# A change to a kernel

A Trainium2 kernel in Tile for eight cores. Each change is traced through the code before it is run; then its result is given, and at the end why.

## The inputs

From the reference program:

~~~python
kernel_name = 'mk_hybrid_d1_jaxref_r8_9d45ff'
~~~

The reference program's inputs, by name, type and shape, before any split over the cores:

~~~text
L0_attn_a_x: bfloat16 [8, 256, 128]
L0_attn_a_norm_scale: bfloat16 [128]
L0_attn_a_in_w: bfloat16 [128, 512]
L0_attn_a_in_b: bfloat16 [512]
L0_attn_a_conv_w: bfloat16 [4, 256]
L0_attn_a_conv_b: bfloat16 [256]
L0_attn_a_xproj_w: bfloat16 [256, 96]
L0_attn_a_dt_w: bfloat16 [64, 256]
L0_attn_a_dt_b: bfloat16 [256]
L0_attn_a_A_log: bfloat16 [256, 16]
L0_attn_a_D: bfloat16 [256]
L0_attn_a_out_w: bfloat16 [256, 128]
L0_attn_a_out_b: bfloat16 [128]
L0_attn_b_W_uv: bfloat16 [128, 640]
L0_attn_b_b_uv: bfloat16 [640]
L0_attn_b_gamma: bfloat16 [2, 128]
L0_attn_b_beta: bfloat16 [2, 128]
L0_attn_b_W_out: bfloat16 [256, 128]
L0_attn_b_b_out: bfloat16 [128]
L0_ffn_router_w: bfloat16 [128, 8]
L0_ffn_w_gate: bfloat16 [8, 128, 352]
L0_ffn_w_up: bfloat16 [8, 128, 352]
L0_ffn_w_down: bfloat16 [8, 352, 128]
~~~

## The kernel

This version passes the check below.

~~~python
import concourse.bass as bass
import concourse.tile as tile
from concourse import mybir
F32 = mybir.dt.float32
BF = mybir.dt.bfloat16
ACT = mybir.ActivationFunctionType
ALU = mybir.AluOpType
P = 128
T = 256
H = 128
I = 256
N = 16
R = 64
K = 4
E = 8
INTER = 352
NT = E * INTER // P
SILU_SET = "silu_and_others"
EXP_SET = "natural_log_exp_and_others"
def input_shard_spec():
    return {"L0_attn_a_x": (("core_a", "core_b", "hbm"), None, None)}
def mixed_tiles():
    res = []
    for e in range(1, E):
        if (e * INTER) % P:
            res.append(((e * INTER) // P, e, (e * INTER) % P))
    return res
class Moe:
    def __init__(self, net, tag, src, dtype):
        self.net, self.tag, self.src = net, tag, src
        self.res = net.t([P, H], dtype, "res_" + tag)
        self.dW = net.t([P, E, P], BF, "dW_" + tag)
        self.xs = net.t([P, E, P], BF, "xs_" + tag)
        self.hd = net.t([P, NT, P], BF, "hid_" + tag)
        self.sg = net.t([P, NT, P], BF, "sg_" + tag)
        self.po, self.pu = None, {}
    def norm(self):
        net, nc, tag = self.net, self.net.nc, self.tag
        self.mv, self.rs = net.stats(self.src[:], tag)
        self.xc = net.t([P, H], F32, "xc_" + tag)
        nc.vector.tensor_scalar(out=self.xc[:], in0=self.src[:], scalar1=self.mv[:, 0:1], scalar2=None, op0=ALU.subtract)
    def evac(self, eng, out, in_):
        if eng is self.net.nc.scalar:
            self.net.act(out, in_, ACT.Copy)
        else:
            eng.tensor_copy(out=out, in_=in_)
    def route(self, eng):
        net = self.net
        xcT = net.t([P, P], F32, "xcT_" + self.tag)
        pt = net.bank("T")
        net.mm(pt[:, :P], self.xc[:], net.identf[:], True, True)
        self.evac(eng, xcT[:], pt[:, :P])
        self.pr = net.bank("ACC")
        net.mm(self.pr[:, :E], xcT[:], net.routerf[:], True, True)
    def scale(self):
        net = self.net
        self.xn = net.t([P, H], BF, "xn_" + self.tag)
        net.nc.vector.tensor_scalar(out=self.xn[:], in0=self.xc[:], scalar1=self.rs[:], scalar2=None, op0=ALU.mult)
    def transpose(self, eng):
        net = self.net
        self.xT = net.t([P, P], BF, "xT_" + self.tag)
        pt = net.bank("T")
        net.mm(pt[:, :P], self.xn[:], net.ident[:], True, True)
        self.evac(eng, self.xT[:], pt[:, :P])
    def top2(self):
        net, nc, tag, pr = self.net, self.net.nc, self.tag, self.pr
        top = net.t([P, 8], F32, "top" + tag)
        nmid = net.t([P, 1], F32, "nmid" + tag)
        self.d = net.t([P, E], F32, "d" + tag)
        self.sel = net.t([P, E], F32, "sel" + tag)
        nc.vector.max(out=top[:], in_=pr[:, :E])
        nc.vector.tensor_scalar(out=nmid[:], in0=top[:, 0:1], scalar1=top[:, 1:2], scalar2=0.5, op0=ALU.add, op1=ALU.mult)
        nc.vector.tensor_scalar(out=self.d[:], in0=pr[:, :E], scalar1=nmid[:], scalar2=None, op0=ALU.subtract)
        nc.vector.tensor_scalar(out=self.sel[:], in0=pr[:, :E], scalar1=top[:, 1:2], scalar2=0.5, op0=ALU.is_ge, op1=ALU.mult)
        net.act(self.d[:], self.d[:], ACT.Tanh, scale=self.rs[:])
    def weights(self):
        net = self.net
        self.we = net.t([P, E], F32, "we" + self.tag)
        net.nc.vector.scalar_tensor_tensor(out=self.we[:], in0=self.d[:], scalar=1.0, in1=self.sel[:], op0=ALU.add, op1=ALU.mult)
    def spread(self):
        for e in range(0, E, 4):
            self.net.diag(self.dW[:, e : e + 4], self.we[:, e : e + 4], 4)
    def experts(self, k):
        net, es = self.net, slice(4 * k, 4 * k + 4)
        pxs = net.bank("T")
        net.mm(pxs[:], self.xn[:], self.dW[:, es].rearrange("p e t -> p (e t)"), True, True)
        net.act(self.xs[:, es].rearrange("p e t -> p (e t)"), pxs[:], ACT.Copy)
    def gate(self, k):
        net, w = self.net, min(4, NT - 4 * k)
        wgf = net.wg[:].rearrange("p e i -> p (e i)")
        pg = net.bank("A")
        for q in range(w):
            net.mm(pg[:, q * P : (q + 1) * P], wgf[:, (4 * k + q) * P : (4 * k + q + 1) * P], self.xT[:], True, True)
        net.act(self.sg[:, 4 * k : 4 * k + w].rearrange("p g t -> p (g t)"), pg[:, : w * P], ACT.Silu)
    def up(self, k):
        net, w = self.net, min(4, NT - 4 * k)
        wuf = net.wu[:].rearrange("p e i -> p (e i)")
        pu = self.pu[k] = net.bank("B")
        for q in range(w):
            gg = 4 * k + q
            o = pu[:, q * P : (q + 1) * P]
            if gg in net.mixed:
                e, _, z = net.mixed[gg]
                net.mm(o, net.wuz[:, z, 0], self.xs[:, e - 1], True, False)
                net.mm(o, net.wuz[:, z, 1], self.xs[:, e], False, True)
            else:
                net.mm(o, wuf[:, gg * P : (gg + 1) * P], self.xs[:, gg * P // INTER], True, True)
    def hid(self, k):
        w = min(4, NT - 4 * k)
        gs = slice(4 * k, 4 * k + w)
        self.net.nc.vector.tensor_tensor(out=self.hd[:, gs].rearrange("p g t -> p (g t)"), in0=self.pu.pop(k)[:, : w * P],
                                         in1=self.sg[:, gs].rearrange("p g t -> p (g t)"), op=ALU.mult)
    def down(self, k):
        net = self.net
        if k == 0:
            self.po = net.bank("ACC")
        for g in range(4 * k, min(4 * k + 4, NT)):
            net.mm(self.po[:, :H], self.hd[:, g], net.wd[:, g], g == 0, g == NT - 1)
    def finish(self):
        self.net.nc.vector.tensor_tensor(out=self.res[:], in0=self.po[:, :H], in1=self.src[:], op=ALU.add)
class Gau:
    def __init__(self, net, s, src):
        self.net, self.s, self.src = net, s, src
        self.tag, self.ts = f"g{s}", slice(s * P, (s + 1) * P)
    def norm(self):
        self.mv, self.rs = self.net.stats(self.src[:], self.tag)
    def scale(self):
        net = self.net
        self.xn = net.t([P, H], BF, "xn_" + self.tag)
        net.nc.vector.tensor_scalar(out=self.xn[:], in0=self.src[:], scalar1=self.mv[:, 0:1], scalar2=self.rs[:],
                                    op0=ALU.subtract, op1=ALU.mult)
    transpose, evac = Moe.transpose, Moe.evac
    def qk(self):
        net, nc, g = self.net, self.net.nc, self.net.gbf
        base = net.t([P, P], BF, "base" + self.tag)
        pb = net.bank("T")
        net.mm(pb[:, :P], net.buv[:, 512:640], net.ones[:, :P], True, False)
        net.mm(pb[:, :P], net.wuv[:, 512:640], self.xT[:], False, True)
        net.act(base[:], pb[:, :P], ACT.Silu)
        nc.vector.tensor_scalar(out=net.kT[:, self.ts], in0=base[:], scalar1=g[:, 1:2], scalar2=g[:, 3:4], op0=ALU.mult, op1=ALU.add)
        nc.vector.tensor_scalar(out=net.qT[:, self.ts], in0=base[:], scalar1=g[:, 0:1], scalar2=g[:, 2:3], op0=ALU.mult, op1=ALU.add)
    def vu(self):
        net = self.net
        pv = net.bank("T")
        net.mm(pv[:, :256], net.ones[:, :P], net.buv[:, 256:512], True, False)
        net.mm(pv[:, :256], self.xT[:], net.wuv[:, 256:512], False, True)
        net.act(net.v[:, self.s], pv[:, :256], ACT.Silu)
        pu = net.bank("T")
        for c in range(2):
            cs = slice(c * P, (c + 1) * P)
            net.mm(pu[:, cs], net.buv[:, cs], net.ones[:, :P], True, False)
            net.mm(pu[:, cs], net.wuv[:, cs], self.xT[:], False, True)
        net.act(net.u[:, :, self.ts], pu[:, :T].rearrange("p (c t) -> p c t", c=2), ACT.Silu)
class Attn:
    def __init__(self, net, s, g):
        self.net, self.s, self.src, self.ts = net, s, g.src, g.ts
        self.res = net.t([P, H], F32, f"x3_{s}")
    def scores(self):
        net, nc = self.net, self.net.nc
        psc = net.bank("B")
        for j in range(2):
            net.mm(psc[:, j * P : (j + 1) * P], net.kT[:, j * P : (j + 1) * P], net.qT[:, self.ts], True, True)
        rl = net.t([P, 2 * P], BF, f"rl{self.s}")
        self.sq = net.t([P, 2, P], BF, f"sq{self.s}")
        if self.s == 0:
            nc.vector.tensor_scalar(out=rl[:], in0=psc[:, :T], scalar1=0.0, scalar2=None, op0=ALU.max)
        else:
            net.act(rl[:], psc[:, :T], ACT.Relu)
        nc.vector.tensor_tensor(out=self.sq[:].rearrange("p j n -> p (j n)"), in0=rl[:], in1=rl[:], op=ALU.mult)
    def apply(self):
        net = self.net
        pa = net.bank("A")
        for c in range(2):
            for j in range(2):
                net.mm(pa[:, c * P : (c + 1) * P], net.v[:, j, c * P : (c + 1) * P], self.sq[:, j], j == 0, j == 1)
        self.ua = net.t([P, 2, P], BF, f"ua{self.s}")
        net.nc.vector.tensor_tensor(out=self.ua[:], in0=pa[:, :T].rearrange("p (c t) -> p c t", c=2),
                                    in1=net.u[:, :, self.ts], op=ALU.mult)
    def out(self):
        net = self.net
        po = net.bank("ACC")
        net.mm(po[:, :H], net.ones[:, :P], net.b_out[:], True, False)
        for c in range(2):
            net.mm(po[:, :H], self.ua[:, c], net.w_out[:, c], False, c == 1)
        net.nc.vector.tensor_tensor(out=self.res[:], in0=po[:, :H], in1=self.src[:], op=ALU.add)
class Net:
    def __init__(self, tc, ins, out, sb, pools):
        self.tc, self.nc, self.ins, self.out = tc, tc.nc, ins, out
        self.sb, self.pools = sb, pools
    def t(self, shape, dtype, name, **kw):
        return self.sb.tile(shape, dtype, name=name, **kw)
    def bank(self, tag):
        return self.pools[tag].tile([P, 512], F32, name="ps_" + tag)
    def mm(self, out, lhsT, rhs, start, stop):
        return self.nc.tensor.matmul(out, lhsT=lhsT, rhs=rhs, start=start, stop=stop)
    def act(self, out, in_, func, **kw):
        return self.nc.scalar.activation(out=out, in_=in_, func=func, **kw)
    def diag(self, out, col, n):
        self.nc.gpsimd.affine_select(out=out, in_=col.unsqueeze(2).broadcast_to([P, n, P]), pattern=[[0, n], [-1, P]],
                                     base=0, channel_multiplier=1, compare_op=ALU.is_equal, fill=0.0)
    def consts(self):
        nc = self.nc
        warm = self.t([P, 512], BF, "warm")
        nc.vector.memset(warm[:], 1.0)
        self.mhalf = self.t([P, 1], F32, "mhalf")
        nc.vector.memset(self.mhalf[:], -0.5)
        self.ones = self.t([1, T], BF, "ones")
        nc.vector.memset(self.ones[:], 1.0)
        self.xT = self.t([P, K - 1 + T], BF, "xT")
        nc.vector.memset(self.xT[:, : K - 1], 0.0)
        self.b5 = self.t([K + 1, I], BF, "b5")
        nc.vector.memset(self.b5[:], 1.0)
        self.aall = self.t([P, 4, 4, 4, P], F32, "aall")
        nc.vector.memset(self.aall[:].rearrange("p a b c t -> p (a b c) t")[:, :, 0:1], 0.0)
        self.ident = self.t([P, P], BF, "ident")
        nc.gpsimd.memset(self.ident[:], 1.0)
        nc.gpsimd.affine_select(out=self.ident[:], in_=self.ident[:], pattern=[[-1, P]], base=0,
                                channel_multiplier=1, compare_op=ALU.is_equal, fill=0.0)
        self.identf = self.t([P, P], F32, "identf")
        nc.gpsimd.tensor_copy(out=self.identf[:], in_=self.ident[:])
        self.mask = self.t([K + 1, T], BF, "mask")
        nc.gpsimd.memset(self.mask[:], 1.0)
        nc.gpsimd.affine_select(out=self.mask[:], in_=self.mask[:], pattern=[[1, T]], base=1 - K,
                                channel_multiplier=1, compare_op=ALU.is_ge, fill=0.0)
        wb = self.bank("B")
        for _ in range(10):
            self.mm(wb[:], warm[:, :P], warm[:], True, True)
    def loads(self):
        nc, i, t = self.nc, self.ins, self.t
        sp, aq, pq = nc.sync, nc.scalar, nc.gpsimd
        row = lambda ap: ap.rearrange("(o i) -> o i", o=1)
        self.x = [t([P, H], BF, f"x{s}") for s in range(2)]
        self.in_w = t([P, 2 * I], BF, "in_w")
        self.convw_bc = t([P, K, I], BF, "convw_bc")
        self.alog = t([P, 2, N], BF, "alog")
        self.xproj = t([P, 2, R + 2 * N], BF, "xproj")
        self.dt_w = t([R, I], BF, "dt_w")
        self.nscale = t([P, 1], BF, "nscale")
        self.c5 = t([K + 1, I], BF, "c5")
        self.dt_b = t([1, I], BF, "dt_b")
        self.dcol = t([P, 2], BF, "dcol")
        self.in_bg = t([1, I], BF, "in_bg")
        sp.dma_start(out=self.x[0][:], in_=i["L0_attn_a_x"][0, 0:P, :])
        aq.dma_start(out=self.in_w[:, :I], in_=i["L0_attn_a_in_w"][:, :I])
        sp.dma_start(out=self.x[1][:], in_=i["L0_attn_a_x"][0, P:T, :])
        aq.dma_start(out=self.convw_bc[:], in_=i["L0_attn_a_conv_w"][:, :].partition_broadcast(P))
        sp.dma_start(out=self.alog[:], in_=i["L0_attn_a_A_log"][:, :].rearrange("(c p) n -> p c n", p=P))
        pq.dma_start(out=self.nscale[:], in_=i["L0_attn_a_norm_scale"][:].rearrange("(p o) -> p o", o=1))
        sp.dma_start(out=self.xproj[:], in_=i["L0_attn_a_xproj_w"][:, :].rearrange("(c p) r -> p c r", p=P))
        sp.dma_start(out=self.dt_w[:], in_=i["L0_attn_a_dt_w"][:, :])
        sp.dma_start(out=self.c5[:K], in_=i["L0_attn_a_conv_w"][:, :])
        sp.dma_start(out=self.b5[:K], in_=i["L0_attn_a_in_b"][:I].partition_broadcast(K))
        sp.dma_start(out=self.c5[K:], in_=row(i["L0_attn_a_conv_b"][:]))
        sp.dma_start(out=self.dt_b[:], in_=row(i["L0_attn_a_dt_b"][:]))
        sp.dma_start(out=self.in_w[:, I:], in_=i["L0_attn_a_in_w"][:, I:])
        sp.dma_start(out=self.in_bg[:], in_=row(i["L0_attn_a_in_b"][I:]))
        sp.dma_start(out=self.dcol[:], in_=i["L0_attn_a_D"][:].rearrange("(c p) -> p c", p=P))
    def late_loads(self):
        nc, i, t = self.nc, self.ins, self.t
        sp = nc.sync
        row = lambda ap: ap.rearrange("(o i) -> o i", o=1)
        self.out_w = t([P, 2, H], BF, "out_w")
        sp.dma_start(out=self.out_w[:], in_=i["L0_attn_a_out_w"][:, :].rearrange("(c p) h -> p c h", p=P))
        self.out_b = t([1, H], BF, "out_b")
        sp.dma_start(out=self.out_b[:], in_=row(i["L0_attn_a_out_b"][:]))
        self.router = t([P, E], BF, "router")
        sp.dma_start(out=self.router[:], in_=i["L0_ffn_router_w"][:, :])
        self.wg = t([P, E, INTER], BF, "wg")
        self.wu = t([P, E, INTER], BF, "wu")
        self.wd = t([P, NT, H], BF, "wd")
        h2 = E // 2
        for a in range(2):
            es = slice(a * h2, (a + 1) * h2)
            sp.dma_start(out=self.wg[:, es], in_=i["L0_ffn_w_gate"][es].rearrange("e h i -> h e i"))
            sp.dma_start(out=self.wu[:, es], in_=i["L0_ffn_w_up"][es].rearrange("e h i -> h e i"))
        sp.dma_start(out=self.wd[:], in_=i["L0_ffn_w_down"][:, :, :].flatten().rearrange("(n p h) -> p n h", p=P, h=H))
        self.wuv = t([P, 640], BF, "wuv")
        sp.dma_start(out=self.wuv[:], in_=i["L0_attn_b_W_uv"][:, :])
        self.buv = t([1, 640], BF, "buv")
        sp.dma_start(out=self.buv[:], in_=row(i["L0_attn_b_b_uv"][:]))
        self.gb = t([P, 4], BF, "gb")
        sp.dma_start(out=self.gb[:, 0:2], in_=i["L0_attn_b_gamma"][:, :].rearrange("g p -> p g"), allow_slow_non_contiguous=True)
        sp.dma_start(out=self.gb[:, 2:4], in_=i["L0_attn_b_beta"][:, :].rearrange("g p -> p g"), allow_slow_non_contiguous=True)
        self.w_out = t([P, 2, H], BF, "w_out")
        sp.dma_start(out=self.w_out[:], in_=i["L0_attn_b_W_out"][:, :].rearrange("(c p) h -> p c h", p=P))
        self.b_out = t([1, H], BF, "b_out")
        sp.dma_start(out=self.b_out[:], in_=row(i["L0_attn_b_b_out"][:]))
    def stats(self, src, tag, rms=False):
        nc = self.nc
        st = self.t([P, 6], F32, "st_" + tag)
        mv = self.t([P, 2], F32, "mv_" + tag)
        ve = self.t([P, 1], F32, "ve_" + tag)
        rs = self.t([P, 1], F32, "rs_" + tag)
        nc.vector.bn_stats(out=st[:], in_=src)
        nc.vector.bn_aggr(out=mv[:], in_=st[:])
        if rms:
            nc.vector.tensor_scalar(out=ve[:], in0=mv[:, 1:2], scalar1=1.0 + 1e-6, scalar2=1e-11, op0=ALU.mult, op1=ALU.add)
        else:
            nc.vector.tensor_scalar(out=ve[:], in0=mv[:, 1:2], scalar1=1e-5, scalar2=None, op0=ALU.add)
        nc.gpsimd.tensor_tensor(out=rs[:], in0=ve[:], in1=self.mhalf[:], op=ALU.pow)
        return mv, rs
    def mamba_pre(self):
        nc, t, tc = self.nc, self.t, self.tc
        ident, T3 = self.ident, (lambda ap: ap.rearrange("p (c t) -> p c t", c=2))
        nc.scalar.preload_act_table_set(EXP_SET)
        self.a_neg = t([P, 2, N], F32, "a_neg")
        self.act(self.a_neg[:], self.alog[:], ACT.Exp)
        nc.scalar.preload_act_table_set(SILU_SET)
        nsc = t([P, 1], F32, "nsc")
        wk = t([P, K, I], BF, "wk")
        xn = [t([P, H], BF, f"xn_m{s}") for s in range(2)]
        mv, rs = [None] * 2, [None] * 2
        for s in range(2):
            mv[s], rs[s] = self.stats(self.x[s][:], f"m{s}", rms=True)
        nc.vector.tensor_copy(out=nsc[:], in_=self.nscale[:])
        pt = [None] * 2
        for s in range(2):
            nc.vector.tensor_scalar(out=xn[s][:], in0=self.x[s][:], scalar1=mv[s][:, 0:1], scalar2=rs[s][:],
                                    op0=ALU.subtract, op1=ALU.mult)
            pt[s] = self.bank("T")
            self.mm(pt[s][:, :P], xn[s][:], ident[:], True, True)
        def make_wk(c):
            cs = slice(c * P, (c + 1) * P)
            nc.vector.tensor_tensor(out=wk[:, :, cs], in0=self.in_w[:, cs].unsqueeze(1).broadcast_to([P, K, P]),
                                    in1=self.convw_bc[:, :, cs], op=ALU.mult)
        def make_xT(s):
            nc.vector.tensor_scalar(out=self.xT[:, K - 1 + s * P : K - 1 + (s + 1) * P], in0=pt[s][:, :P], scalar1=nsc[:],
                                    scalar2=None, op0=ALU.mult)
        make_wk(0)
        make_xT(0)
        make_wk(1)
        make_xT(1)
        nc.vector.tensor_tensor(out=self.c5[:], in0=self.c5[:], in1=self.b5[:], op=ALU.mult)
        nc.vector.tensor_scalar(out=self.a_neg[:], in0=self.a_neg[:], scalar1=-1.0, scalar2=None, op0=ALU.mult)
        xpT = t([R, 2, P], BF, "xpT")
        px = self.bank("B")
        for c in range(2):
            self.mm(px[:R, c * P : (c + 1) * P], self.xproj[:, c, :R], ident[:], True, True)
        self.act(xpT[:].rearrange("p c i -> p (c i)"), px[:R, :T], ACT.Copy)
        wz = t([P, 2, I], BF, "wz")
        self.conv = conv = t([P, 2, T], BF, "conv")
        self.dA = t([P, 2, N, P], BF, "dA")
        self.dB = t([P, 2, N, P], BF, "dB")
        self.dC = t([P, 2, N, P], BF, "dC")
        for q in range(4):
            self.diag(self.dA[:, 0, 4 * q : 4 * q + 4], self.a_neg[:, 0, 4 * q : 4 * q + 4], 4)
        pc = [None] * 2
        for s in range(2):
            ts = slice(s * P, (s + 1) * P)
            pc[s] = self.bank("A")
            for c in range(2):
                cs = slice(c * P, (c + 1) * P)
                for k in range(K):
                    self.mm(pc[s][:, cs], wk[:, k, cs], self.xT[:, s * P + k : s * P + k + P], k == 0, False)
                self.mm(pc[s][:, cs], self.c5[:, cs], self.mask[:, ts], False, True)
            if s == 0:
                pw = self.bank("B")
                for c in range(2):
                    self.mm(pw[:, c * I : (c + 1) * I], xpT[:, c], self.dt_w[:], True, True)
                self.act(wz[:].rearrange("p c i -> p (c i)"), pw[:], ACT.Copy)
            self.act(conv[:, :, ts], T3(pc[s][:, :T]), ACT.Silu)
        nc.scalar.preload_act_table_set(EXP_SET)
        self.bc = t([P, 2, 2 * N], F32, "bc")
        self.delta = t([P, 2, T], BF, "delta")
        self.dxT = t([P, 2, 2, P], BF, "dxT")
        zm = t([P, 2, T], F32, "zm")
        dx = t([P, 2, T], BF, "dx")
        pz, pb = [None] * 2, [None] * 2
        def z_mm(s):
            ts = slice(s * P, (s + 1) * P)
            pz[s] = self.bank("ACC")
            for c in range(2):
                cs = slice(c * P, (c + 1) * P)
                self.mm(pz[s][:, cs], self.dt_b[:, cs], self.ones[:, :P], True, False)
                for k in range(2):
                    self.mm(pz[s][:, cs], wz[:, k, cs], conv[:, k, ts], False, k == 1)
        def bc_mm(s):
            pb[s] = self.bank("T")
            for c in range(2):
                self.mm(pb[s][:, : 2 * N], conv[:, c, s * P : (s + 1) * P], self.xproj[:, c, R:], c == 0, c == 1)
        def z_min(s, cr):
            ts = slice(s * P, (s + 1) * P)
            nc.vector.tensor_scalar(out=zm[:, cr, ts], in0=T3(pz[s][:, :T])[:, cr], scalar1=30.0, scalar2=None, op0=ALU.min)
        def bc_evac(s):
            nc.vector.tensor_copy(out=self.bc[:, s], in_=pb[s][:, : 2 * N])
        def z_exp(s, cr):
            ts = slice(s * P, (s + 1) * P)
            self.act(zm[:, cr, ts], zm[:, cr, ts], ACT.Exp)
        def z_ln(s, cr):
            ts = slice(s * P, (s + 1) * P)
            self.act(zm[:, cr, ts], zm[:, cr, ts], ACT.Ln, bias=1.0)
        def z_delta(s, cr):
            ts = slice(s * P, (s + 1) * P)
            nc.vector.tensor_tensor(out=self.delta[:, cr, ts], in0=zm[:, cr, ts], in1=T3(pz[s][:, :T])[:, cr], op=ALU.max)
            nc.vector.tensor_tensor(out=dx[:, cr, ts], in0=self.delta[:, cr, ts], in1=conv[:, cr, ts], op=ALU.mult)
        def dx_t(s, c, pd):
            self.mm(pd[:, c * P : (c + 1) * P], dx[:, c, s * P : (s + 1) * P], ident[:], True, True)
        c0, c1, cc = slice(0, 1), slice(1, 2), slice(0, 2)
        z_mm(0)
        bc_mm(0)
        z_mm(1)
        bc_mm(1)
        z_min(0, c0)
        z_min(0, c1)
        bc_evac(0)
        z_min(1, cc)
        bc_evac(1)
        for q in range(4):
            self.diag(self.dB[:, 0, 4 * q : 4 * q + 4], self.bc[:, 0, 4 * q : 4 * q + 4], 4)
        z_exp(0, c0)
        z_ln(0, c0)
        z_exp(0, c1)
        z_ln(0, c1)
        z_exp(1, cc)
        z_delta(0, c0)
        self.expo(0)
        pd = self.bank("T")
        dx_t(0, 0, pd)
        nc.vector.tensor_copy(out=self.dxT[:, 0, 0], in_=pd[:, :P])
        z_delta(0, c1)
        self.dbx(0)
        self.expo(1)
        z_ln(1, cc)
        dx_t(0, 1, pd)
        nc.vector.tensor_copy(out=self.dxT[:, 0, 1], in_=pd[:, P : 2 * P])
        self.dbx(1)
        self.expo(2)
        self.scan(0)
        z_delta(1, cc)
        pd1 = self.bank("T")
        for c in range(2):
            dx_t(1, c, pd1)
        nc.vector.tensor_copy(out=self.dxT[:, 1].rearrange("p c i -> p (c i)"), in_=pd1[:, :T])
        for q in range(4):
            self.diag(self.dA[:, 1, 4 * q : 4 * q + 4], self.a_neg[:, 1, 4 * q : 4 * q + 4], 4)
        self.a0 = a0 = t([P, 2, N], F32, "a0")
        self.ah = t([P, 2, N], BF, "ah")
        dl = t([P, 2], F32, "dl")
        nc.gpsimd.tensor_copy(out=dl[:], in_=self.delta[:, :, P])
        for c in range(2):
            nc.gpsimd.tensor_scalar(out=a0[:, c], in0=self.a_neg[:, c], scalar1=dl[:, c : c + 1], scalar2=None, op0=ALU.mult)
        for q in range(4):
            self.diag(self.dC[:, 0, 4 * q : 4 * q + 4], self.bc[:, 0, N + 4 * q : N + 4 * q + 4], 4)
    def idx(self, j):
        return j // 8, (j // 4) % 2, j % 4
    def expo(self, j):
        s, c, q = self.idx(j)
        pe = self.bank("A")
        for r in range(4):
            self.mm(pe[:, r * P : (r + 1) * P], self.dA[:, c, 4 * q + r], self.delta[:, c, s * P : (s + 1) * P], True, True)
        self.act(self.aall[:, s * 2 + c, q, :, 1:], pe[:].rearrange("p (r t) -> p r t", r=4)[:, :, 1:], ACT.Exp)
    def dbx(self, j):
        s, c, q = self.idx(j)
        pb = self.pb[j] = self.bank("B")
        self.mm(pb[:], self.dxT[:, s, c], self.dB[:, s, 4 * q : 4 * q + 4].rearrange("p n t -> p (n t)"), True, s == 0)
        if s == 1:
            self.mm(pb[:].rearrange("p (r t) -> p r t", r=4)[:, :, 0], self.ident[:], self.ah[:, c, 4 * q : 4 * q + 4], False, True)
    def scan(self, j):
        s, c, q = self.idx(j)
        self.nc.vector.tensor_tensor_scan(
            out=self.h[:, s, c, 4 * q : 4 * q + 4].rearrange("p r t -> p (r t)"),
            data0=self.aall[:, s * 2 + c, q].rearrange("p r t -> p (r t)"),
            data1=self.pb.pop(j)[:], initial=0.0, op0=ALU.mult, op1=ALU.add)
    def carry(self, c):
        self.nc.gpsimd.tensor_tensor(out=self.ah[:, c], in0=self.a0[:, c], in1=self.h[:, 0, c, :, P - 1], op=ALU.mult)
    def tr(self, j):
        s, c, q = self.idx(j)
        ph = self.bank("T")
        for r in range(4):
            self.mm(ph[:, r * P : (r + 1) * P], self.h[:, s, c, 4 * q + r], self.ident[:], True, True)
        hT = self.hT[j] = self.t([P, 4, P], BF, "hT", bufs=4)
        self.act(hT[:].rearrange("p r i -> p (r i)"), ph[:], ACT.Copy)
    def cm(self, j):
        s, c, q = self.idx(j)
        if q == 0:
            self.pys[s, c] = self.bank("ACC")
            self.mm(self.pys[s, c][:, :P], self.dD[:, c], self.conv[:, c, s * P : (s + 1) * P], True, False)
        hT = self.hT.pop(j)
        for r in range(4):
            self.mm(self.pys[s, c][:, :P], hT[:, r], self.dC[:, s, 4 * q + r], False, q == 3 and r == 3)
    def ssm_out(self, s, c):
        ts = slice(s * P, (s + 1) * P)
        self.nc.vector.tensor_tensor(out=self.ssm[:, c, ts], in0=self.pys[s, c][:, :P], in1=self.gate[:, c, ts], op=ALU.mult)
    def gates(self):
        for s in range(2):
            pg = self.bank("T")
            for c in range(2):
                cs = slice(c * P, (c + 1) * P)
                self.mm(pg[:, cs], self.in_w[:, I + c * P : I + (c + 1) * P], self.xT[:, K - 1 + s * P : K - 1 + (s + 1) * P], True, False)
                self.mm(pg[:, cs], self.in_bg[:, cs], self.ones[:, :P], False, True)
            self.act(self.gate[:, :, s * P : (s + 1) * P], pg[:, :T].rearrange("p (c t) -> p c t", c=2), ACT.Silu)
    def out_proj(self, s):
        ts = slice(s * P, (s + 1) * P)
        po = self.bank("ACC")
        self.mm(po[:, :H], self.ones[:, :P], self.out_b[:], True, False)
        for c in range(2):
            self.mm(po[:, :H], self.ssm[:, c, ts], self.out_w[:, c], False, c == 1)
        self.nc.vector.tensor_tensor(out=self.x1[s][:], in0=po[:, :H], in1=self.x[s][:], op=ALU.add)
    def pad_up(self):
        nc = self.nc
        self.mixed = {g: (e, sp, k) for k, (g, e, sp) in enumerate(mixed_tiles())}
        self.wuz = self.t([P, len(self.mixed), 2, P], BF, "wuz")
        nc.gpsimd.memset(self.wuz[:], 0.0)
        wuf = self.wu[:].rearrange("p e i -> p (e i)")
        for g, (e, sp, k) in self.mixed.items():
            nc.gpsimd.tensor_copy(out=self.wuz[:, k, 0, :sp], in_=wuf[:, g * P : g * P + sp])
            nc.gpsimd.tensor_copy(out=self.wuz[:, k, 1, sp:], in_=wuf[:, g * P + sp : (g + 1) * P])
    def gau_consts(self):
        nc, t = self.nc, self.t
        self.gbf = t([P, 4], F32, "gbf")
        nc.gpsimd.tensor_copy(out=self.gbf[:], in_=self.gb[:])
        nc.gpsimd.tensor_scalar(out=self.gbf[:, 0:1], in0=self.gbf[:, 0:1], scalar1=1.0 / T, scalar2=None, op0=ALU.mult)
        nc.gpsimd.tensor_scalar(out=self.gbf[:, 2:3], in0=self.gbf[:, 2:3], scalar1=1.0 / T, scalar2=None, op0=ALU.mult)
        self.routerf = t([P, E], F32, "routerf")
        nc.gpsimd.tensor_copy(out=self.routerf[:], in_=self.router[:])
        self.qT = t([P, T], BF, "qT")
        self.kT = t([P, T], BF, "kT")
        self.v = t([P, 2, 256], BF, "v")
        self.u = t([P, 2, T], BF, "u")
    def run(self):
        with self.tc.manual_schedule(engines={mybir.EngineType.PE, mybir.EngineType.Activation, mybir.EngineType.DVE,
                                              mybir.EngineType.Pool}):
            self.body()
    def body(self):
        tc, nc, t = self.tc, self.nc, self.t
        self.pb, self.hT, self.pys = {}, {}, {}
        self.h = t([P, 2, 2, N, P], BF, "h")
        self.ssm = t([P, 2, T], BF, "ssm")
        self.gate = t([P, 2, T], BF, "gate")
        self.dD = t([P, 2, P], BF, "dD")
        self.x1 = [t([P, H], F32, f"x1_{s}") for s in range(2)]
        self.consts()
        self.loads()
        self.late_loads()
        self.mamba_pre()
        m0, m1 = Moe(self, "f00", self.x1[0], F32), Moe(self, "f01", self.x1[1], F32)
        for k in range(7):
            if k:
                self.scan(k)
            self.expo(2 * k + 3)
            if k < 6:
                self.expo(2 * k + 4)
            self.dbx(k + 2)
            if k == 1:
                for q in range(4):
                    self.diag(self.dB[:, 1, 4 * q : 4 * q + 4], self.bc[:, 1, 4 * q : 4 * q + 4], 4)
                self.diag(self.dD[:], self.dcol[:], 2)
            if k == 2:
                self.act(self.a0[:], self.a0[:], ACT.Exp)
            if k == 3:
                self.carry(0)
            if k == 4:
                for q in range(4):
                    self.diag(self.dC[:, 1, 4 * q : 4 * q + 4], self.bc[:, 1, N + 4 * q : N + 4 * q + 4], 4)
        nc.scalar.preload_act_table_set(SILU_SET)
        self.gates()
        tr, cm = self.tr, self.cm
        self.scan(7)
        self.carry(1)
        self.pad_up()
        self.gau_consts()
        tr(0), self.dbx(9), tr(1), cm(0), tr(2)
        self.scan(8)
        self.dbx(10), cm(1), tr(3), cm(2), tr(4)
        self.scan(9)
        self.dbx(11), cm(3), tr(5), cm(4), tr(6)
        self.scan(10)
        self.ssm_out(0, 0)
        self.dbx(12), cm(5), tr(7), cm(6), tr(8), cm(7)
        self.scan(11)
        self.ssm_out(0, 1)
        self.out_proj(0)
        m0.norm()
        self.dbx(13), cm(8), tr(9)
        m0.route(nc.scalar)
        self.scan(12)
        m0.scale()
        self.dbx(14), tr(10), cm(9)
        m0.transpose(nc.scalar)
        tr(11), cm(10)
        self.scan(13)
        m0.top2()
        self.dbx(15), cm(11), m0.gate(0), m0.gate(1), tr(12)
        self.scan(14)
        self.ssm_out(1, 0)
        m0.weights()
        m0.spread()
        m0.gate(2), m0.gate(3)
        cm(12), tr(13)
        m0.experts(0)
        cm(13), tr(14), m0.gate(4)
        self.scan(15)
        m0.experts(1)
        m0.up(0), m0.up(1)
        m0.hid(0)
        cm(14), tr(15), m0.gate(5)
        m0.hid(1)
        m0.up(2), cm(15)
        m0.hid(2)
        self.ssm_out(1, 1)
        self.out_proj(1)
        m1.norm()
        m0.up(3)
        m1.route(nc.scalar)
        m0.hid(3)
        m1.scale()
        m0.up(4), m1.transpose(nc.scalar), m0.down(0), m0.down(1), m0.down(2)
        m0.hid(4)
        m1.top2()
        m0.up(5), m1.gate(0), m1.gate(1), m0.down(3)
        m0.hid(5)
        m1.weights()
        m1.spread()
        m1.gate(2), m1.gate(3), m0.down(4)
        m1.experts(0)
        m0.down(5)
        m0.finish()
        g0, g1 = Gau(self, 0, m0.res), Gau(self, 1, m1.res)
        m1.up(0), m1.gate(4)
        m1.experts(1)
        g0.norm()
        m1.hid(0)
        g0.scale()
        m1.up(1), g0.transpose(nc.vector), m1.up(2), m1.gate(5)
        m1.hid(1)
        g0.qk()
        m1.hid(2)
        m1.up(3), g0.vu(), m1.down(0), m1.down(1), m1.up(4)
        m1.hid(3)
        m1.down(2), m1.up(5)
        m1.hid(4)
        m1.down(3)
        m1.hid(5)
        m1.down(4), m1.down(5)
        m1.finish()
        g1.norm()
        g1.scale()
        g1.transpose(nc.vector)
        g1.qk()
        g1.vu()
        a = [Attn(self, s, g) for s, g in enumerate((g0, g1))]
        a[0].scores(), a[1].scores()
        a[0].apply(), a[1].apply()
        a[0].out(), a[1].out()
        m0, m1 = Moe(self, "f10", a[0].res, BF), Moe(self, "f11", a[1].res, BF)
        m0.norm()
        m0.route(nc.scalar)
        m0.scale()
        m0.transpose(nc.vector)
        m1.norm()
        m0.top2()
        m1.scale()
        m0.weights()
        m0.spread()
        m0.gate(0), m0.gate(1), m0.experts(0), m0.gate(2), m0.up(0), m0.up(1)
        m0.hid(0)
        m1.route(nc.scalar)
        m0.experts(1), m0.gate(3), m0.up(2)
        m0.hid(1)
        m1.top2()
        m1.transpose(nc.scalar)
        m0.up(3), m0.gate(4), m0.down(0)
        m0.hid(2)
        m1.weights()
        m1.spread()
        m0.up(4), m0.gate(5), m0.down(1)
        m0.hid(3)
        m0.up(5), m1.gate(0), m0.down(2), m1.experts(0)
        m0.hid(4)
        m1.up(0), m1.gate(1), m0.down(3)
        m0.hid(5)
        m1.up(1), m1.gate(2), m0.down(4)
        m1.hid(0)
        m0.down(5)
        m0.finish()
        m1.experts(1)
        for q in range(1, 6):
            if q + 1 < 6:
                m1.up(q + 1)
            if q + 2 < 6:
                m1.gate(q + 2)
            m1.hid(q)
            m1.down(q - 1)
        m1.down(5)
        m1.finish()
        x4 = [m0.res, m1.res]
        every = [t([P, 8, H], BF, f"every{s}") for s in range(2)]
        with tc.collective(replica_groups=[list(range(8))], shared_outs=[e[:] for e in every], sems=2) as cc:
            for s in range(2):
                cc.remote_dma_broadcast_einops(every[s][:], x4[s][:], remote_sem=cc.sems[s], repeat="R p f -> S p R f")
            for s in range(2):
                cc.wait_inc(cc.sems[s], 16, acquire=[every[s][:]])
        for s in range(2):
            nc.sync.dma_start(out=self.out[:, s * P : (s + 1) * P, :].rearrange("r p h -> p r h"), in_=every[s][:])
def kernel(tc: tile.TileContext, ins: dict, outs: list) -> None:
    ps = bass.MemoryType.PSUM
    with tc.tile_pool(name="sb", bufs=1) as sb, \
         tc.tile_pool(name="psA", bufs=2, space=ps) as psA, tc.tile_pool(name="psB", bufs=2, space=ps) as psB, \
         tc.tile_pool(name="psC", bufs=2, space=ps) as psC, tc.tile_pool(name="psT", bufs=2, space=ps) as psT:
        Net(tc, ins, outs[0], sb, {"A": psA, "B": psB, "ACC": psC, "T": psT}).run()
~~~

## The check

Each version is built for the chip and then run in the instruction-level simulator with its race detector on. The run must end, and the outputs must be finite and agree with the reference within bounds. A version can fail by a data race, a semaphore race, a deadlock, NaN or inf, wrong values, a read of memory that it has not written, or a refusal by the build. The simulator fills memory that was never written with NaN and refuses most reads of bytes that still belong to an earlier tile. Tile gives a tile its slot at its first write; tiles of one tag take their slots in the order in which the code first writes them, while other ready work may be reordered; a deadlock over slots is found when the kernel is built.

## Change 1, to the kernel above

~~~diff
--- before.py
+++ after.py
@@ -200,31 +200,31 @@
                                      base=0, channel_multiplier=1, compare_op=ALU.is_equal, fill=0.0)
     def consts(self):
         nc = self.nc
-        warm = self.t([P, 512], BF, "warm")
-        nc.vector.memset(warm[:], 1.0)
+        self.warm = self.t([P, P], BF, "warm")
+        nc.vector.memset(self.warm[:], 1.0)
         self.mhalf = self.t([P, 1], F32, "mhalf")
         nc.vector.memset(self.mhalf[:], -0.5)
         self.ones = self.t([1, T], BF, "ones")
         nc.vector.memset(self.ones[:], 1.0)
         self.xT = self.t([P, K - 1 + T], BF, "xT")
         nc.vector.memset(self.xT[:, : K - 1], 0.0)
-        self.b5 = self.t([K + 1, I], BF, "b5")
-        nc.vector.memset(self.b5[:], 1.0)
         self.aall = self.t([P, 4, 4, 4, P], F32, "aall")
         nc.vector.memset(self.aall[:].rearrange("p a b c t -> p (a b c) t")[:, :, 0:1], 0.0)
         self.ident = self.t([P, P], BF, "ident")
         nc.gpsimd.memset(self.ident[:], 1.0)
         nc.gpsimd.affine_select(out=self.ident[:], in_=self.ident[:], pattern=[[-1, P]], base=0,
                                 channel_multiplier=1, compare_op=ALU.is_equal, fill=0.0)
-        self.identf = self.t([P, P], F32, "identf")
-        nc.gpsimd.tensor_copy(out=self.identf[:], in_=self.ident[:])
+        self.busy(7)
+    def consts2(self):
+        nc = self.nc
         self.mask = self.t([K + 1, T], BF, "mask")
         nc.gpsimd.memset(self.mask[:], 1.0)
         nc.gpsimd.affine_select(out=self.mask[:], in_=self.mask[:], pattern=[[1, T]], base=1 - K,
                                 channel_multiplier=1, compare_op=ALU.is_ge, fill=0.0)
+    def busy(self, n):
         wb = self.bank("B")
-        for _ in range(10):
-            self.mm(wb[:], warm[:, :P], warm[:], True, True)
+        for _ in range(n):
+            self.mm(wb[:].rearrange("p (a b) -> p a b", a=4), self.warm[:], self.warm[:].unsqueeze(1).broadcast_to([P, 4, P]), True, True)
     def loads(self):
         nc, i, t = self.nc, self.ins, self.t
         sp, aq, pq = nc.sync, nc.scalar, nc.gpsimd
@@ -237,20 +237,22 @@
         self.dt_w = t([R, I], BF, "dt_w")
         self.nscale = t([P, 1], BF, "nscale")
         self.c5 = t([K + 1, I], BF, "c5")
+        self.b5 = t([K + 1, I], BF, "b5")
+        nc.vector.memset(self.b5[:], 1.0)
         self.dt_b = t([1, I], BF, "dt_b")
         self.dcol = t([P, 2], BF, "dcol")
         self.in_bg = t([1, I], BF, "in_bg")
+        pq.dma_start(out=self.nscale[:], in_=i["L0_attn_a_norm_scale"][:].rearrange("(p o) -> p o", o=1))
+        pq.dma_start(out=self.c5[:K], in_=i["L0_attn_a_conv_w"][:, :])
+        pq.dma_start(out=self.b5[:K], in_=i["L0_attn_a_in_b"][:I].partition_broadcast(K))
+        pq.dma_start(out=self.c5[K:], in_=row(i["L0_attn_a_conv_b"][:]))
         sp.dma_start(out=self.x[0][:], in_=i["L0_attn_a_x"][0, 0:P, :])
         aq.dma_start(out=self.in_w[:, :I], in_=i["L0_attn_a_in_w"][:, :I])
         sp.dma_start(out=self.x[1][:], in_=i["L0_attn_a_x"][0, P:T, :])
         aq.dma_start(out=self.convw_bc[:], in_=i["L0_attn_a_conv_w"][:, :].partition_broadcast(P))
         sp.dma_start(out=self.alog[:], in_=i["L0_attn_a_A_log"][:, :].rearrange("(c p) n -> p c n", p=P))
-        pq.dma_start(out=self.nscale[:], in_=i["L0_attn_a_norm_scale"][:].rearrange("(p o) -> p o", o=1))
         sp.dma_start(out=self.xproj[:], in_=i["L0_attn_a_xproj_w"][:, :].rearrange("(c p) r -> p c r", p=P))
         sp.dma_start(out=self.dt_w[:], in_=i["L0_attn_a_dt_w"][:, :])
-        sp.dma_start(out=self.c5[:K], in_=i["L0_attn_a_conv_w"][:, :])
-        sp.dma_start(out=self.b5[:K], in_=i["L0_attn_a_in_b"][:I].partition_broadcast(K))
-        sp.dma_start(out=self.c5[K:], in_=row(i["L0_attn_a_conv_b"][:]))
         sp.dma_start(out=self.dt_b[:], in_=row(i["L0_attn_a_dt_b"][:]))
         sp.dma_start(out=self.in_w[:, I:], in_=i["L0_attn_a_in_w"][:, I:])
         sp.dma_start(out=self.in_bg[:], in_=row(i["L0_attn_a_in_b"][I:]))
@@ -309,12 +311,8 @@
         nsc = t([P, 1], F32, "nsc")
         wk = t([P, K, I], BF, "wk")
         xn = [t([P, H], BF, f"xn_m{s}") for s in range(2)]
-        mv, rs = [None] * 2, [None] * 2
-        for s in range(2):
-            mv[s], rs[s] = self.stats(self.x[s][:], f"m{s}", rms=True)
-        nc.vector.tensor_copy(out=nsc[:], in_=self.nscale[:])
-        pt = [None] * 2
-        for s in range(2):
+        mv, rs, pt, pc = [None] * 2, [None] * 2, [None] * 2, [None] * 2
+        def make_xn(s):
             nc.vector.tensor_scalar(out=xn[s][:], in0=self.x[s][:], scalar1=mv[s][:, 0:1], scalar2=rs[s][:],
                                     op0=ALU.subtract, op1=ALU.mult)
             pt[s] = self.bank("T")
@@ -326,17 +324,25 @@
         def make_xT(s):
             nc.vector.tensor_scalar(out=self.xT[:, K - 1 + s * P : K - 1 + (s + 1) * P], in0=pt[s][:, :P], scalar1=nsc[:],
                                     scalar2=None, op0=ALU.mult)
+        def conv_mm(s, c):
+            cs = slice(c * P, (c + 1) * P)
+            for k in range(K):
+                self.mm(pc[s][:, cs], wk[:, k, cs], self.xT[:, s * P + k : s * P + k + P], k == 0, False)
+            self.mm(pc[s][:, cs], self.c5[:, cs], self.mask[:, s * P : (s + 1) * P], False, True)
+        for s in range(2):
+            mv[s], rs[s] = self.stats(self.x[s][:], f"m{s}", rms=True)
+            if s == 0:
+                nc.vector.tensor_copy(out=nsc[:], in_=self.nscale[:])
+        self.consts2()
+        make_xn(0)
+        make_xT(0)
         make_wk(0)
-        make_xT(0)
+        make_xn(1)
+        nc.vector.tensor_tensor(out=self.c5[:], in0=self.c5[:], in1=self.b5[:], op=ALU.mult)
         make_wk(1)
+        nc.vector.tensor_scalar(out=self.a_neg[:], in0=self.a_neg[:], scalar1=-1.0, scalar2=None, op0=ALU.mult)
         make_xT(1)
-        nc.vector.tensor_tensor(out=self.c5[:], in0=self.c5[:], in1=self.b5[:], op=ALU.mult)
-        nc.vector.tensor_scalar(out=self.a_neg[:], in0=self.a_neg[:], scalar1=-1.0, scalar2=None, op0=ALU.mult)
         xpT = t([R, 2, P], BF, "xpT")
-        px = self.bank("B")
-        for c in range(2):
-            self.mm(px[:R, c * P : (c + 1) * P], self.xproj[:, c, :R], ident[:], True, True)
-        self.act(xpT[:].rearrange("p c i -> p (c i)"), px[:R, :T], ACT.Copy)
         wz = t([P, 2, I], BF, "wz")
         self.conv = conv = t([P, 2, T], BF, "conv")
         self.dA = t([P, 2, N, P], BF, "dA")
@@ -344,21 +350,20 @@
         self.dC = t([P, 2, N, P], BF, "dC")
         for q in range(4):
             self.diag(self.dA[:, 0, 4 * q : 4 * q + 4], self.a_neg[:, 0, 4 * q : 4 * q + 4], 4)
-        pc = [None] * 2
-        for s in range(2):
-            ts = slice(s * P, (s + 1) * P)
-            pc[s] = self.bank("A")
-            for c in range(2):
-                cs = slice(c * P, (c + 1) * P)
-                for k in range(K):
-                    self.mm(pc[s][:, cs], wk[:, k, cs], self.xT[:, s * P + k : s * P + k + P], k == 0, False)
-                self.mm(pc[s][:, cs], self.c5[:, cs], self.mask[:, ts], False, True)
-            if s == 0:
-                pw = self.bank("B")
-                for c in range(2):
-                    self.mm(pw[:, c * I : (c + 1) * I], xpT[:, c], self.dt_w[:], True, True)
-                self.act(wz[:].rearrange("p c i -> p (c i)"), pw[:], ACT.Copy)
-            self.act(conv[:, :, ts], T3(pc[s][:, :T]), ACT.Silu)
+        px, pw = self.bank("B"), self.bank("ACC")
+        pc[0], pc[1] = self.bank("A"), self.bank("A")
+        conv_mm(0, 0)
+        for c in range(2):
+            self.mm(px[:R, c * P : (c + 1) * P], self.xproj[:, c, :R], ident[:], True, True)
+        self.act(xpT[:].rearrange("p c i -> p (c i)"), px[:R, :T], ACT.Copy)
+        conv_mm(0, 1)
+        self.act(conv[:, :, :P], T3(pc[0][:, :T]), ACT.Silu)
+        for c in range(2):
+            self.mm(pw[:, c * I : (c + 1) * I], xpT[:, c], self.dt_w[:], True, True)
+        nc.vector.tensor_copy(out=wz[:].rearrange("p c i -> p (c i)"), in_=pw[:])
+        conv_mm(1, 0)
+        conv_mm(1, 1)
+        self.act(conv[:, :, P:], T3(pc[1][:, :T]), ACT.Silu)
         nc.scalar.preload_act_table_set(EXP_SET)
         self.bc = t([P, 2, 2 * N], F32, "bc")
         self.delta = t([P, 2, T], BF, "delta")
@@ -408,29 +413,37 @@
         for q in range(4):
             self.diag(self.dB[:, 0, 4 * q : 4 * q + 4], self.bc[:, 0, 4 * q : 4 * q + 4], 4)
         z_exp(0, c0)
+        z_exp(0, c1)
         z_ln(0, c0)
-        z_exp(0, c1)
         z_ln(0, c1)
         z_exp(1, cc)
+        self.busy(5)
         z_delta(0, c0)
+        z_delta(0, c1)
         self.expo(0)
         pd = self.bank("T")
         dx_t(0, 0, pd)
         nc.vector.tensor_copy(out=self.dxT[:, 0, 0], in_=pd[:, :P])
-        z_delta(0, c1)
+        self.expo(1)
+        pd1 = self.bank("T")
+        dx_t(0, 1, pd1)
         self.dbx(0)
-        self.expo(1)
-        z_ln(1, cc)
-        dx_t(0, 1, pd)
-        nc.vector.tensor_copy(out=self.dxT[:, 0, 1], in_=pd[:, P : 2 * P])
         self.dbx(1)
         self.expo(2)
+        z_ln(1, cc)
         self.scan(0)
+        nc.vector.tensor_copy(out=self.dxT[:, 0, 1], in_=pd1[:, P : 2 * P])
+        self.expo(3)
+        self.expo(4)
+        self.scan(1)
         z_delta(1, cc)
-        pd1 = self.bank("T")
+        self.dbx(2)
+        pd2 = self.bank("T")
         for c in range(2):
-            dx_t(1, c, pd1)
-        nc.vector.tensor_copy(out=self.dxT[:, 1].rearrange("p c i -> p (c i)"), in_=pd1[:, :T])
+            dx_t(1, c, pd2)
+        nc.vector.tensor_copy(out=self.dxT[:, 1].rearrange("p c i -> p (c i)"), in_=pd2[:, :T])
+        self.expo(5)
+        self.expo(6)
         for q in range(4):
             self.diag(self.dA[:, 1, 4 * q : 4 * q + 4], self.a_neg[:, 1, 4 * q : 4 * q + 4], 4)
         self.a0 = a0 = t([P, 2, N], F32, "a0")
@@ -441,6 +454,8 @@
             nc.gpsimd.tensor_scalar(out=a0[:, c], in0=self.a_neg[:, c], scalar1=dl[:, c : c + 1], scalar2=None, op0=ALU.mult)
         for q in range(4):
             self.diag(self.dC[:, 0, 4 * q : 4 * q + 4], self.bc[:, 0, N + 4 * q : N + 4 * q + 4], 4)
+        self.identf = t([P, P], F32, "identf")
+        nc.gpsimd.tensor_copy(out=self.identf[:], in_=self.ident[:])
     def idx(self, j):
         return j // 8, (j // 4) % 2, j % 4
     def expo(self, j):
@@ -465,7 +480,7 @@
         self.nc.gpsimd.tensor_tensor(out=self.ah[:, c], in0=self.a0[:, c], in1=self.h[:, 0, c, :, P - 1], op=ALU.mult)
     def tr(self, j):
         s, c, q = self.idx(j)
-        ph = self.bank("T")
+        ph = self.bank("AT"[j % 2])
         for r in range(4):
             self.mm(ph[:, r * P : (r + 1) * P], self.h[:, s, c, 4 * q + r], self.ident[:], True, True)
         hT = self.hT[j] = self.t([P, 4, P], BF, "hT", bufs=4)
@@ -483,7 +498,7 @@
         self.nc.vector.tensor_tensor(out=self.ssm[:, c, ts], in0=self.pys[s, c][:, :P], in1=self.gate[:, c, ts], op=ALU.mult)
     def gates(self):
         for s in range(2):
-            pg = self.bank("T")
+            pg = self.bank("A")
             for c in range(2):
                 cs = slice(c * P, (c + 1) * P)
                 self.mm(pg[:, cs], self.in_w[:, I + c * P : I + (c + 1) * P], self.xT[:, K - 1 + s * P : K - 1 + (s + 1) * P], True, False)
@@ -529,80 +544,80 @@
         self.gate = t([P, 2, T], BF, "gate")
         self.dD = t([P, 2, P], BF, "dD")
         self.x1 = [t([P, H], F32, f"x1_{s}") for s in range(2)]
+        self.loads()
         self.consts()
-        self.loads()
         self.late_loads()
         self.mamba_pre()
         m0, m1 = Moe(self, "f00", self.x1[0], F32), Moe(self, "f01", self.x1[1], F32)
-        for k in range(7):
-            if k:
-                self.scan(k)
-            self.expo(2 * k + 3)
-            if k < 6:
-                self.expo(2 * k + 4)
-            self.dbx(k + 2)
-            if k == 1:
+        nx = 7
+        for k in range(2, 8):
+            self.scan(k)
+            self.dbx(k + 1)
+            for _ in range(2 if k % 2 else 3):
+                if nx < 16:
+                    self.expo(nx)
+                    nx += 1
+            if k == 2:
+                self.act(self.a0[:], self.a0[:], ACT.Exp)
                 for q in range(4):
                     self.diag(self.dB[:, 1, 4 * q : 4 * q + 4], self.bc[:, 1, 4 * q : 4 * q + 4], 4)
                 self.diag(self.dD[:], self.dcol[:], 2)
-            if k == 2:
-                self.act(self.a0[:], self.a0[:], ACT.Exp)
             if k == 3:
                 self.carry(0)
             if k == 4:
                 for q in range(4):
                     self.diag(self.dC[:, 1, 4 * q : 4 * q + 4], self.bc[:, 1, N + 4 * q : N + 4 * q + 4], 4)
-        nc.scalar.preload_act_table_set(SILU_SET)
-        self.gates()
+            if k == 5:
+                nc.scalar.preload_act_table_set(SILU_SET)
+                self.gates()
+        assert nx == 16
         tr, cm = self.tr, self.cm
-        self.scan(7)
         self.carry(1)
         self.pad_up()
         self.gau_consts()
-        tr(0), self.dbx(9), tr(1), cm(0), tr(2)
+        tr(0), tr(1)
         self.scan(8)
-        self.dbx(10), cm(1), tr(3), cm(2), tr(4)
+        self.dbx(9), cm(0), tr(2), cm(1), tr(3), tr(4)
         self.scan(9)
-        self.dbx(11), cm(3), tr(5), cm(4), tr(6)
+        self.dbx(10), cm(2), cm(3), tr(5), cm(4), tr(6)
         self.scan(10)
         self.ssm_out(0, 0)
-        self.dbx(12), cm(5), tr(7), cm(6), tr(8), cm(7)
+        self.dbx(11), cm(5), tr(7), cm(6), tr(8), cm(7)
         self.scan(11)
         self.ssm_out(0, 1)
         self.out_proj(0)
         m0.norm()
-        self.dbx(13), cm(8), tr(9)
+        self.dbx(12), cm(8), tr(9)
         m0.route(nc.scalar)
         self.scan(12)
         m0.scale()
-        self.dbx(14), tr(10), cm(9)
+        self.dbx(13), tr(10), cm(9)
         m0.transpose(nc.scalar)
         tr(11), cm(10)
         self.scan(13)
         m0.top2()
-        self.dbx(15), cm(11), m0.gate(0), m0.gate(1), tr(12)
+        self.dbx(14), cm(11), m0.gate(0), tr(12), m0.gate(1)
         self.scan(14)
         self.ssm_out(1, 0)
         m0.weights()
         m0.spread()
-        m0.gate(2), m0.gate(3)
-        cm(12), tr(13)
+        self.dbx(15), cm(12), tr(13), m0.gate(2)
         m0.experts(0)
-        cm(13), tr(14), m0.gate(4)
+        cm(13), tr(14)
         self.scan(15)
+        m0.up(0)
+        m0.hid(0)
         m0.experts(1)
-        m0.up(0), m0.up(1)
-        m0.hid(0)
-        cm(14), tr(15), m0.gate(5)
+        cm(14), m0.gate(3), tr(15), m0.up(1)
         m0.hid(1)
-        m0.up(2), cm(15)
-        m0.hid(2)
+        cm(15), m0.gate(4), m0.up(2)
         self.ssm_out(1, 1)
         self.out_proj(1)
+        m0.hid(2)
         m1.norm()
-        m0.up(3)
+        m0.up(3), m0.gate(5)
+        m0.hid(3)
         m1.route(nc.scalar)
-        m0.hid(3)
         m1.scale()
         m0.up(4), m1.transpose(nc.scalar), m0.down(0), m0.down(1), m0.down(2)
         m0.hid(4)
@@ -611,19 +626,19 @@
         m0.hid(5)
         m1.weights()
         m1.spread()
-        m1.gate(2), m1.gate(3), m0.down(4)
+        m0.down(4), m1.gate(2), m0.down(5)
         m1.experts(0)
-        m0.down(5)
         m0.finish()
         g0, g1 = Gau(self, 0, m0.res), Gau(self, 1, m1.res)
-        m1.up(0), m1.gate(4)
+        m1.up(0), m1.gate(3)
         m1.experts(1)
         g0.norm()
         m1.hid(0)
         g0.scale()
-        m1.up(1), g0.transpose(nc.vector), m1.up(2), m1.gate(5)
+        m1.up(1), g0.transpose(nc.scalar), m1.up(2), m1.gate(4)
         m1.hid(1)
         g0.qk()
+        m1.gate(5)
         m1.hid(2)
         m1.up(3), g0.vu(), m1.down(0), m1.down(1), m1.up(4)
         m1.hid(3)
@@ -637,9 +652,9 @@
         g1.scale()
         g1.transpose(nc.vector)
         g1.qk()
-        g1.vu()
         a = [Attn(self, s, g) for s, g in enumerate((g0, g1))]
         a[0].scores(), a[1].scores()
+        g1.vu()
         a[0].apply(), a[1].apply()
         a[0].out(), a[1].out()
         m0, m1 = Moe(self, "f10", a[0].res, BF), Moe(self, "f11", a[1].res, BF)
@@ -647,33 +662,33 @@
         m0.route(nc.scalar)
         m0.scale()
         m0.transpose(nc.vector)
+        m0.gate(0)
+        m0.top2()
         m1.norm()
-        m0.top2()
-        m1.scale()
         m0.weights()
         m0.spread()
-        m0.gate(0), m0.gate(1), m0.experts(0), m0.gate(2), m0.up(0), m0.up(1)
+        m1.route(nc.scalar)
+        m1.scale()
+        m0.gate(1), m0.experts(0), m1.transpose(nc.vector), m0.up(0), m0.up(1), m0.experts(1), m0.gate(2)
+        m1.top2()
         m0.hid(0)
-        m1.route(nc.scalar)
-        m0.experts(1), m0.gate(3), m0.up(2)
+        m1.weights()
+        m1.spread()
+        m0.up(2), m0.gate(3)
         m0.hid(1)
-        m1.top2()
-        m1.transpose(nc.scalar)
         m0.up(3), m0.gate(4), m0.down(0)
         m0.hid(2)
-        m1.weights()
-        m1.spread()
+        m1.experts(0)
         m0.up(4), m0.gate(5), m0.down(1)
         m0.hid(3)
-        m0.up(5), m1.gate(0), m0.down(2), m1.experts(0)
+        m0.up(5), m1.gate(0), m0.down(2)
         m0.hid(4)
-        m1.up(0), m1.gate(1), m0.down(3)
+        m1.up(0), m1.gate(1), m0.down(3), m1.experts(1)
         m0.hid(5)
         m1.up(1), m1.gate(2), m0.down(4)
         m1.hid(0)
         m0.down(5)
         m0.finish()
-        m1.experts(1)
         for q in range(1, 6):
             if q + 1 < 6:
                 m1.up(q + 1)
~~~

### Trace

1. The diff in order.
 - `consts`: `warm` shrinks to [128,128]; `b5` and `identf` move out; `busy(7)` writes a B bank; `mask` moves to `consts2`.
 - `loads`: `b5` memset is placed here; three more small DMAs go to the Pool queue.
 - `mamba_pre`, head: `make_xn`, `conv_mm`; `px` in B, `pw` in ACC, `pc` in A; `wz` is evacuated on the vector engine.
 - `mamba_pre`, middle: `busy(5)` on B; `expo(3)` to `expo(6)`, `scan(1)` and `dbx(2)` are pulled in; `pd`, `pd1`, `pd2` in T.
 - `mamba_pre`, tail: `identf` is written.
 - `tr`: tag `"AT"[j % 2]`; `gates`: tag A.
 - `body`: `loads` before `consts`; loop k=2..7 with counter `nx`; reordered `dbx`, `tr`, `cm`, expert and attention calls.

2. Startup writers. `warm` is memset before `busy(7)`. The output view is [128,4,128], 512 fp32 columns, one bank; the moving operand is `warm` broadcast with a zero step, also [128,4,128]. `b5` is memset over 5 rows, then `pq.dma_start(out=self.b5[:K], ...)` overwrites rows 0 to 3, so row 4 stays 1.0. `c5` rows 0 to 3 and row 4 each come from a DMA before the multiply. `consts2()` precedes the first `conv_mm`, and `ident` is written before `make_xn(0)`. Every byte has a writer here.

3. Convolution and `xT`. `conv_mm(0, c)` reads `xT` columns up to 0+3+128=131, so columns 0 to 130, which are the memset columns and `make_xT(0)`. `conv_mm(1, c)` reads 128 to 258, covered after `make_xT(1)`. Both `make_wk` calls come before either. `pw` is read from PSUM by the vector engine into SBUF `wz`, which is legal by the PSUM access table of the Trainium skill. Closed.

4. Can the B slots lock up? Under `manual_schedule` program order stands on the four engines, so with two slots it is enough that for every new bank the second predecessor's last use comes earlier. The sequence is wb, `px`, wb, pb0, pb1, pb2. pb0 needs `px`, read by the `xpT` copy earlier. pb2 from `dbx(2)` needs `scan(0)`, earlier. In the loop `scan(k)` precedes `dbx(k+1)`, which needs `scan(k-1)`: k=2 gives pb3 after `scan(1)`, k=7 gives pb8 after `scan(6)`. Later, `dbx(15)` follows `scan(14)`, and `m0.up(0)` needs `scan(14)`. `m0.up(2)` follows `hid(0)`, `up(3)` follows `hid(1)`. No cycle.

5. T and ACC. pd needs the first bc bank, evacuated by `bc_evac(0)`; `pd1` needs `bc_evac(1)`; `pd2` needs pd, read by the `dxT[:, 0, 0]` copy. ACC runs pw, pz0, pz1; pz1 needs the `wz` copy, earlier. Then pys(0,0), pys(0,1), out_proj bank, pys(1,0), `pr`, pys(1,1): the last needs the slot of `pr` or of pys(1,0), and `m0.top2()` and `ssm_out(1, 0)`, their last reads, both come before `cm(12)`. Closed.

6. A and `hT`. Every A tile has its evacuation issued in the same call or, for `pc`, before `expo(0)`. `hT` has 4 slots: `tr(4)` needs `cm(0)`, and `cm(0), tr(2), cm(1), tr(3), tr(4)` has it earlier; `tr(6)` needs `cm(2)`, also earlier.

7. Counter `nx`. k=2 takes 7, 8, 9; k=3 takes 10, 11; k=4 takes 12, 13, 14; k=5 takes 15, giving 16. The Silu table preload at k=5 follows `expo(15)`, so the assert holds and no Exp lands after it.

8. Does each pulled-forward `expo` have its operands? It reads `self.dA[:, c, 4 * q + r]`, `delta` and writes `aall`. By `idx`, `j // 8, (j // 4) % 2, j % 4`:
 - j=0: s=0, c=0, q=0; j=3: c=0, q=3, so `dA[:, 0, 12..15]`.
 - j=4: s=0, c=1, q=0, so `dA[:, 1, 0..3]`.
 - j=5: `dA[:, 1, 4..7]`; j=6: `dA[:, 1, 8..11]`.
 `delta[:, 1, 0:128]` comes from `z_delta(0, c1)`, earlier. `dA[:, 0]` comes from the first `diag` loop before `px`, earlier.

9. Who writes `dA[:, 1]`? The only line is `self.diag(self.dA[:, 1, 4 * q : 4 * q + 4], self.a_neg[:, 1, ...], 4)`. In the new text it stands after `self.expo(5)` and `self.expo(6)`, while `self.expo(4)` is issued before `scan(1)`. The old text called `expo(4)` only in the loop at k=0, after `mamba_pre` had returned, hence after this loop. The order is thus reversed for j=4, 5, 6.

10. Could dependency tracking or the schedule save it? Dependencies come from program order: for `expo(4)` then `diag`, the pair is a read followed by a write, so the write waits for the read. `dA` is a `bufs=1` tile with its own name, and its slot was taken by the write to `dA[:, 0]`. No earlier line writes the half with index 1; the first `diag` loop names index 0 in all four trips. The matmul of `expo(4)` therefore reads 4 x 128 bf16 columns per partition that nothing has written, on every schedule.

11. What follows downstream? The unwritten bytes hold NaN by the simulator's fill, the product goes to `pe`, Exp writes `aall[:, 1, 0, :, 1:]`, and `scan(4)` would spread NaN into `h`. The unwritten read at the first matmul of `expo(4)` comes before any of that.

12. Remaining pulled work. `scan(1)` has `aall` from `expo(1)` and pb1. `dbx(4)` needs `dxT[:, 0, 1]`, written after `scan(0)`. `dbx(8)` follows `carry(0)` at k=3, after `scan(3)` and after `a0` is exponentiated at k=2. `identf` is ready before `m0.route`. In the attention part `g1.vu()` precedes `apply`, which reads `v` and `u`. None of these fails.

13. Weighing. Slot order, operands and tables hold. One fault is certain on every schedule: `expo(4)`, `expo(5)` and `expo(6)` read `dA[:, 1]` before its sole writer. The forecast is failure by a read of never-written memory; a report worded as NaN on the way is the near alternative.

Verdict before the run: it reads memory that it has not written, or goes out of bounds (chance of passing: 3 in 100).

### Result

The version read memory that it had not written, or went out of bounds.

~~~text
concourse.bass_interp.WorkerFailure: Worker process crashed during simulation: 1 (exit code 1), 2 (exit code 1), 3 (exit code 1), 4 (exit code 1), 5 (exit code 1), 6 (exit code 1), 7 (exit code 1), 8 (exit code 1)
Worker 1 raised RuntimeError: Attempt to read data for sbuf tensor dA_235 (id: 59) accessed memory that's uninitialized
(The other workers' errors are in this exception's `raised`, and on stderr.)
~~~

## Trying a fix

Steps 8 to 10 of the trace found this fault: the uninitialized `dA_235` in worker 1's message is the tile `dA`, whose half with index 1 `expo(4)`, pulled forward, reads first. The repair must put its writing `diag` loop before `expo(4)`; `a_neg` is ready by then.

~~~diff
--- before.py
+++ after.py
@@ -434,4 +434,6 @@
         self.scan(0)
         nc.vector.tensor_copy(out=self.dxT[:, 0, 1], in_=pd1[:, P : 2 * P])
+        for q in range(4):
+            self.diag(self.dA[:, 1, 4 * q : 4 * q + 4], self.a_neg[:, 1, 4 * q : 4 * q + 4], 4)
         self.expo(3)
         self.expo(4)
@@ -445,6 +447,4 @@
         self.expo(5)
         self.expo(6)
-        for q in range(4):
-            self.diag(self.dA[:, 1, 4 * q : 4 * q + 4], self.a_neg[:, 1, 4 * q : 4 * q + 4], 4)
         self.a0 = a0 = t([P, 2, N], F32, "a0")
         self.ah = t([P, 2, N], BF, "ah")
~~~

All of `dA[:, 1]` is now written before `expo(4)`, `expo(5)` and `expo(6)` read it, and Tile makes those matmuls wait for it. The Pool instruction order is unchanged, since no Pool work stood between the two places, so no cycle is added and no space is taken. The remaining risk is a second fault behind the first; a recount of the B and ACC slots, the `carry` calls and the expert order shows none. Chance of passing: 90 in 100.

The patched version passed the check.

The run confirms that the late `diag` loop was the only fault the check met; the patched version was not run on a chip. The patch cures the fault and keeps the pulled-forward `expo` calls. By the code, the loop would also be in time directly after the `dB[:, 0]` loop, since `a_neg` is negated before either place.

## Why change 1 failed

Dependencies follow the written order: a read placed before its only writer gets no dependency on it, and the later write waits for the read instead. In the passing kernel `expo(4)` first ran in the `for k in range(7)` loop, after `mamba_pre` had returned.

A chip would be harmed too (not run): those matmuls would take whatever SBUF held instead of the diagonals, and `scan(4)` to `scan(6)` would use the wrong decays.

The trace in hindsight. The forecast was right. Steps 8 to 10 decided it, and they hold. The failing run confirms the unwritten read of step 10; the NaN of step 11 in `aall` and `h` was not reached. The patched version keeps the same B, T, ACC, A and `hT` order, and its pass settles the doubts closed in steps 2 to 7 and step 12 for the simulator.

To carry over. When a call or a loop trip is moved ahead of its old place, work out its indices and check, for every slice it reads, that the writes which together cover that slice still stand earlier in the code.
